# A change to a kernel

A Trainium2 kernel in Tile for eight cores. Each change is traced through the code before it is run; then its result is given, and at the end why.

## The inputs

From the reference program:

~~~python
kernel_name = 'mk_hybrid_d1_jaxref_r8_0e3858'
~~~

The reference program's inputs, by name, type and shape, before any split over the cores:

~~~text
L0_attn_a_hidden_states: bfloat16 [4, 1024, 128]
L0_attn_a_Wq: bfloat16 [128, 128]
L0_attn_a_bq: bfloat16 [128]
L0_attn_a_Wk: bfloat16 [128, 128]
L0_attn_a_bk: bfloat16 [128]
L0_attn_a_Wv: bfloat16 [128, 128]
L0_attn_a_bv: bfloat16 [128]
L0_attn_a_Wo: bfloat16 [128, 128]
L0_attn_a_bo: bfloat16 [128]
L0_attn_b_Wq: bfloat16 [128, 128]
L0_attn_b_bq: bfloat16 [128]
L0_attn_b_Wk: bfloat16 [128, 128]
L0_attn_b_bk: bfloat16 [128]
L0_attn_b_Wv: bfloat16 [128, 128]
L0_attn_b_bv: bfloat16 [128]
L0_attn_b_Wo: bfloat16 [128, 128]
L0_attn_b_bo: bfloat16 [128]
L0_ffn_gate_w: bfloat16 [32, 128]
L0_ffn_gate_bias: bfloat16 [32]
L0_ffn_expert_gate: bfloat16 [32, 64, 128]
L0_ffn_expert_up: bfloat16 [32, 64, 128]
L0_ffn_expert_down: bfloat16 [32, 128, 64]
L0_ffn_shared_gate: bfloat16 [128, 128]
L0_ffn_shared_up: bfloat16 [128, 128]
L0_ffn_shared_down: bfloat16 [128, 128]
~~~

## The kernel

This version passes the check below.

~~~python
from contextlib import ExitStack
import numpy as np
import ml_dtypes
import concourse.bass as bass
import concourse.tile as tile
from concourse import mybir
from concourse.libnrt import (
    PhysicalAddress,
    get_dma_mask_from_physical,
    logical_to_physical_core_id,
)
from concourse.kernels.custom_comms.operand import DstId, remote_transfer
F32 = mybir.dt.float32
F32R = mybir.dt.float32r
BF16 = mybir.dt.bfloat16
F16 = mybir.dt.float16
I32 = mybir.dt.int32
ACT = mybir.ActivationFunctionType
ALU = mybir.AluOpType
AX = mybir.AxisListType
NC = 8
S, E = 1024, 128
OWN = 512
LH, RH = 25, 9
NK = LH + OWN + RH
QB = 86
NB = 6
SCALE = 8.0 ** -0.5
NEG = -1e30
def input_shard_spec():
    return {"L0_attn_a_hidden_states": (("core_a", "core_b"), None, None)}
def _block(b):
    nq = min(QB, OWN - QB * b)
    return nq, nq + LH + RH
def _mask_table():
    m = np.zeros((2, QB, NB, 128), np.float32)
    for hf in range(2):
        for b in range(NB):
            nq, nk = _block(b)
            i = hf * OWN + QB * b + np.arange(nq)[:, None]
            j = hf * OWN + QB * b - LH + np.arange(nk)[None, :]
            cs = i // 10 * 10
            ce = np.minimum(cs + 10, S)
            ok = ((j >= cs) & (j < ce)) | ((j >= i - 25) & (j < cs))
            ok &= (j >= 0) & (j < S)
            m[hf, :nq, b, :nk] = np.where(ok, 0.0, NEG)
    return m.reshape(2, QB, NB * 128).astype(ml_dtypes.bfloat16)
def _const_f32():
    c = np.zeros((128, 144), np.float32)
    c[:, :128] = np.eye(128)
    for j in range(4):
        c[:, 128 + j] = ((np.arange(128) // 8) % 4 == j) * SCALE
    c[:, 132:140] = -0.5
    return c
def kernel(tc, ins, outs):
    nc = tc.nc
    out = outs[0]
    g = lambda k: ins["L0_" + k]
    V, A, P, T = nc.vector, nc.scalar, nc.gpsimd, nc.tensor
    pid = nc.partition_id()
    hf = pid % 2
    x_in = g("attn_a_hidden_states")
    mask_d = nc.inline_tensor(_mask_table(), name="mask_tab")
    cf_d = nc.inline_tensor(_const_f32(), name="const_f32")
    id_d = nc.inline_tensor(np.eye(128).astype(ml_dtypes.bfloat16), name="ident_b16")
    with (
        nc.allow_low_precision(reason="fp16/bf16 operands with fp32 accumulation"),
        nc.allow_non_contiguous_dma(reason="small bias loads"),
        tc.tile_pool(name="const", bufs=1) as cp,
        tc.tile_pool(name="work", bufs=2) as wp,
        tc.tile_pool(name="big", bufs=1) as bp,
        tc.tile_pool(name="dram", bufs=2, space=bass.MemoryType.DRAM) as dp,
        tc.tile_pool(name="ps_s", bufs=2, space=bass.MemoryType.PSUM) as pss,
        tc.tile_pool(name="ps_m", bufs=2, space=bass.MemoryType.PSUM) as psm,
        tc.tile_pool(name="ps_a", bufs=2, space=bass.MemoryType.PSUM) as psa,
        ExitStack() as ctx,
    ):
        xs = bp.tile([128, OWN], F16, name="xs")
        xr = bp.tile([128, OWN], F16, name="xr")
        gas = [bp.tile([128, 8, 2, E], BF16, name=f"ga{hx}") for hx in range(2)]
        xo = cp.tile([128, 4, E], BF16, name="xo")
        nc.sync.dma_start(
            out=xo[:],
            in_=x_in[0, bass.ds(hf * OWN, OWN), :].rearrange("(t p) e -> p t e", p=128),
        )
        xh = cp.tile([LH + RH, E], BF16, name="xh")
        nc.sync.dma_start(out=xh[0:LH], in_=x_in[0, OWN - LH:OWN, :])
        nc.sync.dma_start(out=xh[LH:LH + RH], in_=x_in[0, OWN:OWN + RH, :])
        cf = cp.tile([128, 144], F32, name="cf")
        nc.scalar.dma_start(out=cf[:], in_=cf_d[:, :])
        ident = cf[:, 0:128]
        hms = cf[:, 128:132]
        nhalf = cf[:, 132:140]
        idb = cp.tile([128, 128], BF16, name="idb")
        nc.scalar.dma_start(out=idb[:], in_=id_d[:, :])
        wT, wn = {}, {}
        small = ("attn_a_Wq", "attn_a_Wk", "attn_a_Wv", "attn_a_Wo",
                 "attn_b_Wq", "attn_b_Wk", "attn_b_Wv", "attn_b_Wo",
                 "ffn_shared_gate", "ffn_shared_up", "ffn_shared_down", "ffn_gate_w")
        for i, k in enumerate(small):
            w = cp.tile([g(k).shape[0], 128], BF16, name=k + "_n")
            (nc.scalar if i < 3 else nc.gpsimd).dma_start(out=w[:], in_=g(k)[:, :])
            wn[k] = w
        dperm = dp.tile([16, 128, 2, 64], BF16, name="dperm")
        for s in range(2):
            nc.sync.dma_start(
                out=dperm[:, :, s], in_=g("ffn_expert_down").rearrange("(e s) h i -> s e h i", s=2)[s])
        egT = cp.tile([128, 16, 128], BF16, name="egT")
        nc.sync.dma_start_transpose(
            egT[:].rearrange("p e i -> p (e i)"), g("ffn_expert_gate").rearrange("e i h -> (e i) h"))
        euT = cp.tile([128, 16, 128], BF16, name="euT")
        nc.sync.dma_start_transpose(
            euT[:].rearrange("p e i -> p (e i)"), g("ffn_expert_up").rearrange("e i h -> (e i) h"))
        edT = cp.tile([128, 16, 128], BF16, name="edT")
        nc.sync.dma_start_transpose(
            edT[:].rearrange("p e h -> p (e h)"), dperm[:].rearrange("e h s i -> (e h) (s i)"))
        def transpose_w(keys, dts):
            ps = psm.tile([128, 512], F32, name="m")
            pb = ps[:].bitcast(BF16)
            for i, k in enumerate(keys):
                n = g(k).shape[0]
                T.transpose(pb[:, 128 * i:128 * i + n], wn[k][:], idb[:n, :n])
            for i, (k, dt) in enumerate(zip(keys, dts)):
                n = g(k).shape[0]
                w = cp.tile([128, n], dt, name=k)
                V.tensor_copy(w[:], pb[:, 128 * i:128 * i + n])
                wT[k] = w
        mk = cp.tile([QB, NB, 128], BF16, name="mk")
        nc.scalar.dma_start(
            out=mk[:],
            in_=mask_d[bass.ds(hf, 1), :, :].rearrange("o q (b k) -> (o q) b k", b=NB))
        bcol_b = cp.tile([128, 4], BF16, name="bcol_b")
        for i, k in enumerate(("attn_a_bq", "attn_a_bv", "attn_b_bq", "attn_b_bk")):
            nc.scalar.dma_start(out=bcol_b[:, i:i + 1], in_=g(k)[:].unsqueeze(1))
        bcol = cp.tile([128, 4], F32, name="bcol")
        P.tensor_copy(bcol[:], bcol_b[:])
        brow = cp.tile([128, 3, 128], BF16, name="brow")
        for i, k in enumerate(("attn_a_bo", "attn_b_bo", "attn_b_bv")):
            nc.scalar.dma_start(out=brow[:, i], in_=g(k)[:].unsqueeze(0).to_broadcast([128, 128]))
        gb_b = cp.tile([128, 32], BF16, name="gb_b")
        nc.scalar.dma_start(out=gb_b[:], in_=g("ffn_gate_bias")[:].unsqueeze(0).to_broadcast([128, 32]))
        transpose_w(small[0:4], [F32] * 4)
        transpose_w(small[4:], [BF16] * 3 + [F32] + [BF16] * 3 + [F32])
        sgT, suT, sdT, gw = (wT["ffn_" + k] for k in ("shared_gate", "shared_up", "shared_down", "gate_w"))
        def layernorm(dst, src, n, t):
            st = wp.tile([128, 4, 6], F32, name="ln_st")
            mv = wp.tile([128, 4, 2], F32, name="ln_mv")
            rs = wp.tile([128, 4], F32, name="ln_rs")
            for i in range(t):
                V.bn_stats(st[:n, i], src[:n, i])
            for i in range(t):
                V.bn_aggr(mv[:n, i], st[:n, i])
            P.tensor_scalar(rs[:n, :t], mv[:n, :t, 1], 1e-5, 1.0, ALU.add, ALU.mult)
            rr = wp.tile([128, 4], F32, name="ln_rr")
            P.tensor_tensor(rr[:n, :t], rs[:n, :t], nhalf[:n, :t], ALU.pow)
            for i in range(t):
                V.tensor_scalar(dst[:n, i], src[:n, i], mv[:n, i, 0:1], rr[:n, i:i + 1],
                                ALU.subtract, ALU.mult)
        xl = bp.tile([128, 4, E], F32, name="xl_a")
        layernorm(xl, xo, 128, 4)
        xlh = bp.tile([128, 1, E], F32, name="xl_h")
        layernorm(xlh, xh[:].unsqueeze(1), LH + RH, 1)
        xT = bp.tile([128, NK], F32, name="xT_a")
        ps = psm.tile([128, 512], F32, name="m")
        for t in range(4):
            T.transpose(ps[:, 128 * t:128 * t + 128], xl[:, t], ident)
        V.tensor_copy(xT[:, LH:LH + OWN], ps[:])
        ps = psm.tile([128, 512], F32, name="m")
        T.transpose(ps[:, 0:LH + RH], xlh[:LH + RH, 0], ident[:LH + RH, :LH + RH])
        V.tensor_copy(xT[:, 0:LH], ps[:, 0:LH])
        V.tensor_copy(xT[:, LH + OWN:], ps[:, LH:LH + RH])
        qm = bp.tile([128, 4, OWN], F32, name="qm_a")
        ps = psm.tile([128, 512], F32, name="m")
        T.matmul(ps[:], lhsT=wT["attn_a_Wq"][:], rhs=xT[:, LH:LH + OWN], start=True, stop=True)
        for j in range(4):
            V.tensor_scalar(qm[:, j], ps[:], bcol[:, 0:1], hms[:, j:j + 1], ALU.add, ALU.mult)
        kT = bp.tile([128, NK], F32, name="kT_a")
        ps = psm.tile([128, 512], F32, name="m")
        T.matmul(ps[:], lhsT=wT["attn_a_Wk"][:], rhs=xT[:, 0:512], start=True, stop=True)
        A.copy(kT[:, 0:512], ps[:])
        ps = psm.tile([128, 512], F32, name="m")
        T.matmul(ps[:, 0:NK - 512], lhsT=wT["attn_a_Wk"][:], rhs=xT[:, 512:], start=True, stop=True)
        A.copy(kT[:, 512:], ps[:, 0:NK - 512])
        oT = bp.tile([128, OWN], F32, name="oT_a")
        for b in range(NB):
            nq, nk = _block(b)
            q0 = QB * b
            psv = psa.tile([128, 512], F32, name="a")
            T.matmul(psv[:nk, 0:128], lhsT=xT[:, q0:q0 + nk], rhs=wT["attn_a_Wv"][:], start=True, stop=True)
            vb = wp.tile([128, 16, 10], F32R, name="vb")
            V.tensor_copy(vb[:nk, :, 0:8], psv[:nk, 0:128].rearrange("p (h d) -> p h d", d=8))
            V.tensor_scalar(vb[:nk, :, 8:10], psv[:nk, 0:32].rearrange("p (h d) -> p h d", d=2),
                            0.0, 1.0, ALU.mult, ALU.add)
            pe = wp.tile([128, 4, 4 * QB], F32R, name="pe")
            for gp in range(2):
                sc = pss.tile([128, 2, 512], F32, name="s")
                for j in range(4):
                    for i in range(2):
                        r = 32 * (2 * gp + i)
                        T.matmul(sc[:nk, i, j * nq:(j + 1) * nq],
                                 lhsT=kT[r:r + 32, q0:q0 + nk], rhs=qm[r:r + 32, j, q0:q0 + nq],
                                 start=(j == 0), stop=False, skip_group_check=True)
                for i in range(2):
                    T.matmul(sc[:nk, i, 0:4 * nq], lhsT=mk[:nq, b, 0:nk],
                             rhs=idb[:nq, 0:nq].unsqueeze(1).to_broadcast([nq, 4, nq]),
                             start=False, stop=True, skip_group_check=True)
                A.activation(pe[:nk, 2 * gp:2 * gp + 2, 0:4 * nq], sc[:nk, :, 0:4 * nq], ACT.Exp)
            acc = psa.tile([128, 512], F32, name="a")
            for h in range(16):
                T.matmul(acc[:nq, h * 10:h * 10 + 10],
                         lhsT=pe[:nk, h // 4, (h % 4) * nq:(h % 4 + 1) * nq], rhs=vb[:nk, h, :],
                         start=True, stop=True, skip_group_check=True)
            av = acc[:nq, 0:160].rearrange("p (h d) -> p h d", d=10)
            rc = wp.tile([128, 16, 1], F32, name="rc")
            V.reciprocal(rc[:nq], av[:, :, 8:9])
            o = wp.tile([128, 16, 8], F32, name="o_a")
            V.tensor_tensor(o[:nq], av[:, :, 0:8], rc[:nq].to_broadcast([nq, 16, 8]), ALU.mult)
            pt = psm.tile([128, 512], F32, name="m")
            T.transpose(pt[:, 0:nq], o[:nq].rearrange("p h d -> p (h d)"), ident[:nq, :nq])
            V.tensor_scalar(oT[:, q0:q0 + nq], pt[:, 0:nq], bcol[:, 1:2], None, ALU.add)
        xb = bp.tile([128, 4, E], F32, name="xb")
        P.tensor_tensor(xb[:], xo[:], brow[:, 0:1].to_broadcast([128, 4, 128]), ALU.add)
        x1 = bp.tile([128, 4, E], F32, name="x1")
        for t in range(4):
            ps = psm.tile([128, 512], F32, name="m")
            T.matmul(ps[:, 0:128], lhsT=oT[:, 128 * t:128 * t + 128], rhs=wT["attn_a_Wo"][:],
                     start=True, stop=True)
            V.tensor_tensor(x1[:, t], ps[:, 0:128], xb[:, t], ALU.add)
        cc = ctx.enter_context(tc.collective(
            replica_groups=[list(range(NC))], sems=3, shared_outs=[xr[:], gas[0][:], gas[1][:]]))
        def moe(xin, hx, dst):
            src = xin[:, 2 * hx:2 * hx + 2]
            xl = wp.tile([128, 2, E], F32, name="xl_m")
            layernorm(xl, src, 128, 2)
            ps = psm.tile([128, 512], F32, name="m")
            for t in range(2):
                T.transpose(ps[:, 128 * t:128 * t + 128], xl[:, t], ident)
            xT32 = wp.tile([128, 256], F32, name="xT32")
            V.tensor_copy(xT32[:], ps[:, 0:256])
            xT16 = wp.tile([128, 256], F16, name="xT16")
            A.copy(xT16[:], ps[:, 0:256])
            pl = psm.tile([128, 512], F32, name="m")
            for t in range(2):
                T.matmul(pl[:, 32 * t:32 * t + 32], lhsT=xT32[:, 128 * t:128 * t + 128], rhs=gw[:],
                         start=True, stop=True, skip_group_check=True)
            sco = wp.tile([128, 2, 32], F32, name="sco")
            A.activation(sco[:].rearrange("p t e -> p (t e)"), pl[:, 0:64], ACT.Tanh, scale=0.5)
            V.tensor_scalar(sco[:], sco[:], 0.5, 0.5, ALU.mult, ALU.add)
            ch = wp.tile([128, 2, 32], F32, name="ch")
            V.tensor_tensor(ch[:], sco[:], gb_b[:].unsqueeze(1).to_broadcast([128, 2, 32]), ALU.add)
            mx = wp.tile([128, 2, 4, 8], F32, name="mx")
            for t in range(2):
                for gr in range(4):
                    V.max(mx[:, t, gr], ch[:, t, 8 * gr:8 * gr + 8])
            gs = wp.tile([128, 2, 8], F32, name="gs")
            V.memset(gs[:], -3e38)
            V.tensor_tensor(gs[:, :, 0:4].unsqueeze(3), mx[:, :, :, 0:1], mx[:, :, :, 1:2], ALU.add)
            gm = wp.tile([128, 2, 8], F32, name="gm")
            for t in range(2):
                V.max(gm[:, t], gs[:, t])
            sel = wp.tile([128, 2, 4], F32, name="sel")
            V.tensor_tensor(sel[:], gs[:, :, 0:4], gm[:, :, 1:2].to_broadcast([128, 2, 4]), ALU.is_ge)
            mkd = wp.tile([128, 2, 32], F32, name="mkd")
            V.tensor_tensor(mkd[:].rearrange("p t (g e) -> p (t g) e", g=4),
                            ch[:].rearrange("p t (g e) -> p (t g) e", g=4),
                            sel[:].rearrange("p t g -> p (t g)").unsqueeze(2).to_broadcast([128, 8, 8]),
                            ALU.mult)
            m8 = wp.tile([128, 2, 8], F32, name="m8")
            rep = wp.tile([128, 2, 32], F32, name="rep")
            for t in range(2):
                V.max(m8[:, t], mkd[:, t])
                V.match_replace(rep[:, t], m8[:, t], mkd[:, t], -1e30)
            wk = wp.tile([128, 2, 32], F32, name="wk")
            V.tensor_tensor(wk[:], mkd[:], rep[:], ALU.not_equal)
            V.tensor_tensor(wk[:], wk[:], sco[:], ALU.mult)
            sm = wp.tile([128, 2], F32, name="sm")
            V.tensor_reduce(sm[:], wk[:], axis=AX.X, op=ALU.add)
            V.tensor_scalar(sm[:], sm[:], 1e-20, 0.4, ALU.add, ALU.mult)
            V.reciprocal(sm[:], sm[:])
            pw = psm.tile([128, 512], F32, name="m")
            for t in range(2):
                V.tensor_scalar(wk[:, t], wk[:, t], sm[:, t:t + 1], None, ALU.mult)
                T.transpose(pw[0:32, 128 * t:128 * t + 128], wk[:, t], ident)
            wTs = wp.tile([32, 256], F16, name="wTs")
            V.tensor_copy(wTs[:], pw[0:32, 0:256])
            wd = dp.tile([32, 256], F16, name="wd")
            nc.sync.dma_start(out=wd[:], in_=wTs[:])
            wB = wp.tile([128, 16, 256], F16, name="wB")
            for s in range(2):
                nc.sync.dma_start(
                    out=wB[64 * s:64 * s + 64],
                    in_=wd[:].rearrange('(e s) t -> s e t', s=2)[s].unsqueeze(0).to_broadcast([64, 16, 256]))
            H = wp.tile([128, 17, 256], F16, name="H")
            for pp in range(9):
                sc = pss.tile([128, 2, 512], F32, name="s")
                n = 2 if pp < 8 else 1
                for k, (we, ws) in enumerate(((egT, sgT), (euT, suT))):
                    for i in range(n):
                        lhsT = we[:, 2 * pp + i] if pp < 8 else ws[:]
                        T.matmul(sc[:, k, 256 * i:256 * i + 256], lhsT=lhsT, rhs=xT16[:],
                                 start=True, stop=True, skip_group_check=True)
                a = wp.tile([128, 512], F16, name="silu")
                A.activation(a[:, 0:256 * n], sc[:, 0, 0:256 * n], ACT.Silu)
                if pp < 8:
                    hu = wp.tile([128, 512], F16, name="hu")
                    V.tensor_tensor(hu[:], a[:], sc[:, 1], ALU.mult)
                    eng = P if pp % 2 == 0 else V
                    eng.tensor_tensor(H[:, 2 * pp:2 * pp + 2].rearrange("p a b -> p (a b)"), hu[:],
                                      wB[:, 2 * pp:2 * pp + 2].rearrange("p a b -> p (a b)"), ALU.mult)
                else:
                    V.tensor_tensor(H[:, 16], a[:, 0:256], sc[:, 1, 0:256], ALU.mult)
            for t in range(2):
                acc = psa.tile([128, 512], F32, name="a")
                for pr in (16, *range(16)):
                    T.matmul(acc[:, 0:128], lhsT=H[:, pr, 128 * t:128 * t + 128],
                             rhs=(edT[:, pr] if pr < 16 else sdT[:]), start=(pr == 16), stop=(pr == 15))
                V.tensor_tensor(dst[:, t], acc[:, 0:128], src[:, t], ALU.add)
        x2 = bp.tile([128, 4, E], F32, name="x2")
        for hx in range(2):
            moe(x1, hx, x2[:, 2 * hx:2 * hx + 2])
        xT3 = bp.tile([128, 2, OWN], F16, name="xT3")
        for hx in range(2):
            xl = wp.tile([128, 2, E], F32, name="xl_m")
            layernorm(xl, x2[:, 2 * hx:2 * hx + 2], 128, 2)
            ps = psm.tile([128, 512], F32, name="m")
            for t in range(2):
                T.transpose(ps[:, 128 * t:128 * t + 128], xl[:, t], ident)
            V.tensor_copy(xT3[:, 0, 256 * hx:256 * hx + 256], ps[:, 0:256])
        V.tensor_copy(xs[:], xT3[:, 0])
        for arm in tc.SwitchCoreId([mybir.EngineType.Pool], n=256):
            dst = logical_to_physical_core_id(arm.logical ^ 1, arm.node_id_4, trn_type="TRN2")
            pa = PhysicalAddress.from_phys(dst)
            mask = get_dma_mask_from_physical(arm.pa.phys, dst)
            cc.remote_dma_fused([remote_transfer(
                dst_ids=[DstId(rid=pa.rid, pnc=pa.pnc)], dma_engine_mask=mask,
                remote_sem=cc.sems[0].sem, src=xs[:], dst=xr[:])])
            cc.wait_inc(cc.sems[0], bin(mask).count("1"), acquire=[xr[:]])
        qb = bp.tile([128, 4, OWN], F16, name="qm_b")
        ps = psm.tile([128, 512], F32, name="m")
        T.matmul(ps[:], lhsT=wT["attn_b_Wq"][:], rhs=xT3[:, 0], start=True, stop=True)
        for j in range(4):
            V.tensor_scalar(qb[:, j], ps[:], bcol[:, 2:3], hms[:, j:j + 1], ALU.add, ALU.mult)
        kb = bp.tile([128, 2, OWN], F16, name="kT_b")
        vp = bp.tile([128, 8, 4, 160], F16, name="vp")
        P.memset(vp[:].rearrange("p a b c -> p (a b c)"), 0.0)
        for src_i, xsrc in ((0, xs), (1, xr)):
            ps = psm.tile([128, 512], F32, name="m")
            T.matmul(ps[:], lhsT=wT["attn_b_Wk"][:], rhs=xsrc[:], start=True, stop=True)
            V.tensor_scalar(kb[:, src_i], ps[:], bcol[:, 3:4], None, ALU.add)
            for t in range(4):
                ps = psm.tile([128, 512], F32, name="m")
                T.matmul(ps[:, 0:128], lhsT=xsrc[:, 128 * t:128 * t + 128], rhs=wT["attn_b_Wv"][:],
                         start=True, stop=True)
                V.tensor_tensor(
                    vp[:, 4 * src_i + t].rearrange("p g (j c) -> p g j c", c=40)[:, :, :, 0:8],
                    ps[:, 0:128].rearrange("p (g j d) -> p g j d", g=4, j=4),
                    brow[:, 2].rearrange("p (g j d) -> p g j d", g=4, j=4), ALU.add)
        x2b = bp.tile([128, 4, E], F32, name="x2b")
        P.tensor_tensor(x2b[:], x2[:], brow[:, 1:2].to_broadcast([128, 4, 128]), ALU.add)
        x3 = bp.tile([128, 4, E], F32, name="x3")
        for qh in range(2):
            qs = slice(256 * qh, 256 * qh + 256)
            oacc = psa.tile([128, 512], F32, name="a")
            for kt in range(8):
                si, t = kt // 4, kt % 4
                e = wp.tile([128, 4, 2, 2, 256], BF16, name="e")
                dn = psm.tile([128, 512], F32, name="m")
                for u in range(4):
                    gp, jj = u % 2, u // 2
                    sc = pss.tile([128, 2, 512], F32, name="s")
                    for jx in range(2):
                        for i in range(2):
                            r = 32 * (2 * gp + i)
                            T.matmul(sc[:, i, 256 * jx:256 * jx + 256],
                                     lhsT=kb[r:r + 32, si, 128 * t:128 * t + 128],
                                     rhs=qb[r:r + 32, 2 * jj + jx, qs],
                                     start=True, stop=True, skip_group_check=True)
                    A.activation(e[:, u].rearrange("p i j q -> p i (j q)"), sc[:], ACT.Exp)
                    for i in range(2):
                        for jx in range(2):
                            T.matmul(dn[:, 0:256], lhsT=idb[:], rhs=e[:, u, i, jx],
                                     start=(u == 0 and i == 0 and jx == 0), stop=(u == 3 and i == 1 and jx == 1))
                rcp = wp.tile([128, 256], BF16, name="rcp")
                V.reciprocal(rcp[:], dn[:, 0:256])
                pn = wp.tile([128, 4, 4, 256], F16, name="pn")
                for u in range(4):
                    eng = P if u == 3 else V
                    eng.tensor_tensor(pn[:, u], e[:, u].rearrange("p i j q -> p (i j) q"),
                                      rcp[:].unsqueeze(1).to_broadcast([128, 4, 256]), ALU.mult)
                for u in range(4):
                    gp, jj = u % 2, u // 2
                    for jx in range(2):
                        for i in range(2):
                            gg, j = 2 * gp + i, 2 * jj + jx
                            T.matmul(oacc[32 * gg:32 * gg + 32, 0:256],
                                     lhsT=vp[:, kt, gg, 32 * j:32 * j + 32], rhs=pn[:, u, 2 * i + jx],
                                     start=(kt == 0 and j == 0), stop=(kt == 7 and j == 3),
                                     skip_group_check=True)
            ob = wp.tile([128, 256], F32, name="ob")
            V.tensor_copy(ob[:], oacc[:, 0:256])
            for t in range(2):
                ps = psm.tile([128, 512], F32, name="m")
                T.matmul(ps[:, 0:128], lhsT=ob[:, 128 * t:128 * t + 128], rhs=wT["attn_b_Wo"][:],
                         start=True, stop=True)
                V.tensor_tensor(x3[:, 2 * qh + t], ps[:, 0:128], x2b[:, 2 * qh + t], ALU.add)
        ov = out.rearrange("b (c t p) e -> p (b c) t e", c=2, p=128)
        for hx in range(2):
            y = bp.tile([128, 2, E], BF16, name=f"y{hx}")
            moe(x3, hx, y)
            ga = gas[hx]
            inc = cc.remote_dma_broadcast_einops(ga[:], y[:], remote_sem=cc.sems[1 + hx],
                                                 repeat="R p t e -> S p R t e")
            cc.wait_inc(cc.sems[1 + hx], inc, acquire=[ga[:]])
            for t in range(2):
                nc.sync.dma_start(out=ov[:, :, 2 * hx + t, :], in_=ga[:, :, t, :])
~~~

## The check

Each version is built for the chip and then run in the instruction-level simulator with its race detector on. The run must end, and the outputs must be finite and agree with the reference within bounds. A version can fail by a data race, a semaphore race, a deadlock, NaN or inf, wrong values, a read of memory that it has not written, or a refusal by the build. The simulator fills memory that was never written with NaN and refuses most reads of bytes that still belong to an earlier tile. Tile gives a tile its slot at its first write; tiles of one tag take their slots in the order in which the code first writes them, while other ready work may be reordered; a deadlock over slots is found when the kernel is built.

## Change 1, to the kernel above

~~~diff
--- before.py
+++ after.py
@@ -69,10 +69,11 @@
         tc.tile_pool(name="const", bufs=1) as cp,
         tc.tile_pool(name="work", bufs=2) as wp,
         tc.tile_pool(name="big", bufs=1) as bp,
+        tc.tile_pool(name="rot3", bufs=3) as rp,
         tc.tile_pool(name="dram", bufs=2, space=bass.MemoryType.DRAM) as dp,
-        tc.tile_pool(name="ps_s", bufs=2, space=bass.MemoryType.PSUM) as pss,
-        tc.tile_pool(name="ps_m", bufs=2, space=bass.MemoryType.PSUM) as psm,
-        tc.tile_pool(name="ps_a", bufs=2, space=bass.MemoryType.PSUM) as psa,
+        tc.tile_pool(name="ps_s", bufs=3, space=bass.MemoryType.PSUM) as pss,
+        tc.tile_pool(name="ps_m", bufs=1, space=bass.MemoryType.PSUM) as psm,
+        tc.tile_pool(name="ps_a", bufs=1, space=bass.MemoryType.PSUM) as psa,
         ExitStack() as ctx,
     ):
         xs = bp.tile([128, OWN], F16, name="xs")
@@ -343,66 +344,86 @@
         kb = bp.tile([128, 2, OWN], F16, name="kT_b")
         vp = bp.tile([128, 8, 4, 160], F16, name="vp")
         P.memset(vp[:].rearrange("p a b c -> p (a b c)"), 0.0)
-        for src_i, xsrc in ((0, xs), (1, xr)):
-            ps = psm.tile([128, 512], F32, name="m")
-            T.matmul(ps[:], lhsT=wT["attn_b_Wk"][:], rhs=xsrc[:], start=True, stop=True)
-            V.tensor_scalar(kb[:, src_i], ps[:], bcol[:, 3:4], None, ALU.add)
-            for t in range(4):
-                ps = psm.tile([128, 512], F32, name="m")
-                T.matmul(ps[:, 0:128], lhsT=xsrc[:, 128 * t:128 * t + 128], rhs=wT["attn_b_Wv"][:],
-                         start=True, stop=True)
-                V.tensor_tensor(
-                    vp[:, 4 * src_i + t].rearrange("p g (j c) -> p g j c", c=40)[:, :, :, 0:8],
-                    ps[:, 0:128].rearrange("p (g j d) -> p g j d", g=4, j=4),
-                    brow[:, 2].rearrange("p (g j d) -> p g j d", g=4, j=4), ALU.add)
         x2b = bp.tile([128, 4, E], F32, name="x2b")
         P.tensor_tensor(x2b[:], x2[:], brow[:, 1:2].to_broadcast([128, 4, 128]), ALU.add)
+        def kv(si, xsrc):
+            ps = pss.tile([128, 2, 512], F32, name="s")
+            T.matmul(ps[:, 0], lhsT=wT["attn_b_Wk"][:], rhs=xsrc[:], start=True, stop=True)
+            for t in range(4):
+                T.matmul(ps[:, 1, 128 * t:128 * t + 128], lhsT=xsrc[:, 128 * t:128 * t + 128],
+                         rhs=wT["attn_b_Wv"][:], start=True, stop=True, skip_group_check=True)
+            V.tensor_scalar(kb[:, si], ps[:, 0], bcol[:, 3:4], None, ALU.add)
+            for t in range(4):
+                V.tensor_tensor(
+                    vp[:, 4 * si + t].rearrange("p g (j c) -> p g j c", c=40)[:, :, :, 0:8],
+                    ps[:, 1, 128 * t:128 * t + 128].rearrange("p (g j d) -> p g j d", g=4, j=4),
+                    brow[:, 2].rearrange("p (g j d) -> p g j d", g=4, j=4), ALU.add)
+        units = [(qh, kt) for qh in range(2) for kt in range(8)]
+        NU = len(units)
+        es, ss, dns, pns, oaccs = {}, {}, {}, {}, {}
         x3 = bp.tile([128, 4, E], F32, name="x3")
-        for qh in range(2):
-            qs = slice(256 * qh, 256 * qh + 256)
-            oacc = psa.tile([128, 512], F32, name="a")
-            for kt in range(8):
-                si, t = kt // 4, kt % 4
-                e = wp.tile([128, 4, 2, 2, 256], BF16, name="e")
-                dn = psm.tile([128, 512], F32, name="m")
-                for u in range(4):
-                    gp, jj = u % 2, u // 2
-                    sc = pss.tile([128, 2, 512], F32, name="s")
-                    for jx in range(2):
-                        for i in range(2):
-                            r = 32 * (2 * gp + i)
-                            T.matmul(sc[:, i, 256 * jx:256 * jx + 256],
-                                     lhsT=kb[r:r + 32, si, 128 * t:128 * t + 128],
-                                     rhs=qb[r:r + 32, 2 * jj + jx, qs],
-                                     start=True, stop=True, skip_group_check=True)
-                    A.activation(e[:, u].rearrange("p i j q -> p i (j q)"), sc[:], ACT.Exp)
-                    for i in range(2):
-                        for jx in range(2):
-                            T.matmul(dn[:, 0:256], lhsT=idb[:], rhs=e[:, u, i, jx],
-                                     start=(u == 0 and i == 0 and jx == 0), stop=(u == 3 and i == 1 and jx == 1))
-                rcp = wp.tile([128, 256], BF16, name="rcp")
-                V.reciprocal(rcp[:], dn[:, 0:256])
-                pn = wp.tile([128, 4, 4, 256], F16, name="pn")
+        def qk(m):
+            qh, kt = units[m // 2]
+            p, si, t = m % 2, kt // 4, kt % 4
+            if p == 0:
+                es[m // 2] = rp.tile([128, 2, 2, 2, 2, 256], BF16, name="e")
+            sc = [pss.tile([128, 2, 512], F32, name="s") for _ in range(2)]
+            for jx in range(2):
+                for gg in range(4):
+                    T.matmul(sc[gg // 2][:, gg % 2, 256 * jx:256 * jx + 256],
+                             lhsT=kb[32 * gg:32 * gg + 32, si, 128 * t:128 * t + 128],
+                             rhs=qb[32 * gg:32 * gg + 32, 2 * p + jx, 256 * qh:256 * qh + 256],
+                             start=True, stop=True, skip_group_check=True)
+            for gp in range(2):
+                A.activation(es[m // 2][:, p, gp].rearrange("p i j q -> p i (j q)"), sc[gp][:], ACT.Exp)
+        def den(m):
+            n, p = m // 2, m % 2
+            if p == 0:
+                dns[n] = psm.tile([128, 512], F32, name="m")
+            for i in range(8):
+                gp, gi, jx = i // 4, i // 2 % 2, i % 2
+                T.matmul(dns[n][:, 0:256], lhsT=idb[:], rhs=es[n][:, p, gp, gi, jx],
+                         start=(p == 0 and i == 0), stop=(p == 1 and i == 7))
+            if p == 1:
+                rcp = rp.tile([128, 256], BF16, name="rcp")
+                V.reciprocal(rcp[:], dns[n][:, 0:256])
+                pns[n] = rp.tile([128, 2, 2, 2, 2, 256], F16, name="pn")
                 for u in range(4):
                     eng = P if u == 3 else V
-                    eng.tensor_tensor(pn[:, u], e[:, u].rearrange("p i j q -> p (i j) q"),
+                    eng.tensor_tensor(pns[n][:, u // 2, u % 2].rearrange("p i j q -> p (i j) q"),
+                                      es[n][:, u // 2, u % 2].rearrange("p i j q -> p (i j) q"),
                                       rcp[:].unsqueeze(1).to_broadcast([128, 4, 256]), ALU.mult)
-                for u in range(4):
-                    gp, jj = u % 2, u // 2
-                    for jx in range(2):
-                        for i in range(2):
-                            gg, j = 2 * gp + i, 2 * jj + jx
-                            T.matmul(oacc[32 * gg:32 * gg + 32, 0:256],
-                                     lhsT=vp[:, kt, gg, 32 * j:32 * j + 32], rhs=pn[:, u, 2 * i + jx],
-                                     start=(kt == 0 and j == 0), stop=(kt == 7 and j == 3),
-                                     skip_group_check=True)
-            ob = wp.tile([128, 256], F32, name="ob")
-            V.tensor_copy(ob[:], oacc[:, 0:256])
-            for t in range(2):
+        def pv(n):
+            qh, kt = units[n]
+            if kt == 0:
+                oaccs[qh] = psa.tile([128, 512], F32, name="a")
+            for j in range(4):
+                for gg in range(4):
+                    T.matmul(oaccs[qh][32 * gg:32 * gg + 32, 0:256],
+                             lhsT=vp[:, kt, gg, 32 * j:32 * j + 32], rhs=pns[n][:, j // 2, gg // 2, gg % 2, j % 2],
+                             start=(kt == 0 and j == 0), stop=(kt == 7 and j == 3), skip_group_check=True)
+            if kt == 7:
+                ob = wp.tile([128, 256], F32, name="ob")
+                V.tensor_copy(ob[:], oaccs[qh][:, 0:256])
                 ps = psm.tile([128, 512], F32, name="m")
-                T.matmul(ps[:, 0:128], lhsT=ob[:, 128 * t:128 * t + 128], rhs=wT["attn_b_Wo"][:],
-                         start=True, stop=True)
-                V.tensor_tensor(x3[:, 2 * qh + t], ps[:, 0:128], x2b[:, 2 * qh + t], ALU.add)
+                for t in range(2):
+                    T.matmul(ps[:, 128 * t:128 * t + 128], lhsT=ob[:, 128 * t:128 * t + 128],
+                             rhs=wT["attn_b_Wo"][:], start=True, stop=True, skip_group_check=True)
+                V.tensor_tensor(x3[:, 2 * qh:2 * qh + 2].rearrange("p t e -> p (t e)"), ps[:, 0:256],
+                                x2b[:, 2 * qh:2 * qh + 2].rearrange("p t e -> p (t e)"), ALU.add)
+        with tc.manual_schedule(engines={mybir.EngineType.PE}):
+            kv(0, xs)
+            qk(0)
+            for m in range(2 * NU):
+                if m == 6:
+                    kv(1, xr)
+                if m + 1 < 2 * NU:
+                    qk(m + 1)
+                den(m)
+                if m % 2 == 0 and m >= 4:
+                    pv(m // 2 - 2)
+            pv(NU - 2)
+            pv(NU - 1)
         ov = out.rearrange("b (c t p) e -> p (b c) t e", c=2, p=128)
         for hx in range(2):
             y = bp.tile([128, 2, E], BF16, name=f"y{hx}")
~~~

### Trace

1. The diff, hunk by hunk.
   - Pool header: new SBUF pool `rot3` (bufs=3). `ps_s` goes 2→3, `ps_m` 2→1 and `ps_a` 2→1.
   - Old K/V loop removed. `kv(si, xsrc)` puts K in bank 0 and V in bank 1 of one `s` tile.
   - `units`, `NU` and the dictionaries are added.
   - `qk(m)`: two `s` tiles per half unit, with `e` from `rp`.
   - `den(m)`: denominator in an `m` tile held across two half units, then `rcp` and `pn` from `rp`.
   - `pv(n)`: `oaccs` in tag `a`. At kt 7 come `ob`, one `m` tile `ps`, and the write of `x3`.
   - The driver runs inside `tc.manual_schedule(engines={mybir.EngineType.PE})`.

2. Does PSUM fit? An `s` tile is 2·512·4 = 4096 bytes, two banks. 3·2 + 1 + 1 = 8 banks, and the Trainium skill gives 8 banks per partition. It fits exactly.

3. Does SBUF fit? `e` and `pn` are each 4096 elements of 2 bytes, 8 KiB, and `rcp` is 512 bytes. Three slots take 49.5 KiB. The two slots taken out of `work` held 33 KiB, so growth is 16.5 KiB. A rough total is about 56 KiB in `big`, 24 in `const`, 60 in `work` and 50 in `rot3`. That is near 190 KiB against about 208 usable, not within 5 KiB of the limit.

4. Do the older stages survive one `m` slot and one `a` slot?
   - In attention A, `psv` is read by the two writes of `vb` and is then free. `acc` follows and is freed by `rc` and `o`. `pt` is freed by `oT`.
   - In `moe`, `ps` ends with `A.copy(xT16[:], ps[:, 0:256])`, `pl` ends with the Tanh, and `pw` ends with `wTs`. No `m` tile there needs a second `m` tile before its own last reader.
   - The `acc` of t=0 is freed by the add into `dst` before t=1 needs it.
   These only serialize.

5. Are the operands of `kv` right? `ps[:, 0]` is [128, 512] in one bank. The four V products start their own groups in disjoint 128-column ranges of bank 1. A later `start=True` clears the bits but not the data, and nothing accumulates there, so earlier columns stay. `vp` was zeroed by `P.memset` before the strided writes, and Tile orders the two by overlap. `kv(1, xr)` runs at m=6. The first use of si=1 is kt=4, half unit 8, issued by `qk(8)` at m=7, so the bytes are written first.

6. Do indices agree between producer and consumer? `qk` writes `es[..][:, p, gp]` as (i, j, q), where gg = 2·gp+i and head column j = 2p+jx. `pv` reads `pns[n][:, j // 2, gg // 2, gg % 2, j % 2]`, that is p, gp, i, jx. They match. `den` sums i = 0..7 over gp, gi, jx for both p, 16 products, with start at the first and stop at the last. The multiply by `rcp` runs over all four (p, gp) pairs. Values agree.

7. Do the `rot3` rotations close?
   - `es[3]` is first written by `qk(6)` at m=5. `es[0]` is last read by the multiplies of `den(1)` at m=1.
   - `pns[3]` is first written after `den(7)` at m=7. `pv(0)` at m=4 is the last reader of `pns[0]`.
   In general `pns[n+3]` comes at m=2n+7 and `pv(n)` at m=2n+4. Both close with room.

8. Can the `s` slots lock? Each `qk` needs two of three. Each is released by its Exp, which needs only matmuls already earlier on TensorE plus an `e` slot, available by step 7. `kv(1)` at m=6 takes one after `qk(6)`, and its readers are on V. No cycle there.

9. Does the single `m` slot close over the driver loop?
   - m=0: `den(0)` takes the slot for `dns[0]`.
   - m=1: `den(1)` finishes it and `V.reciprocal(rcp[:], dns[n][:, 0:256])` releases it.
   - m=2: `den(2)` takes it for `dns[1]`, waiting only on that reciprocal.
   - m=4: `den(4)` takes it for `dns[2]`, and `pv(0)` has kt=0 and takes no `m` tile.
   So at every even m the slot is held by a half-finished denominator when `pv` is called. The question is what happens when that `pv` has kt=7.

10. The call `pv(m // 2 - 2)` gives n=7 at m=18. Order in that trip: `qk(19)`, then `den(18)`, then `pv(7)`. `den(18)` has n=9, p=0, so it runs `dns[9] = psm.tile(...)` and its eight matmuls take the only `m` slot. The stop and the reciprocal of `dns[9]` come in `den(19)`, at m=19.
   `pv(7)` has units[7] = (0, 7). It finishes `oaccs[0]`, copies `ob`, then does `ps = psm.tile([128, 512], F32, name="m")` and `T.matmul(ps[:, 128 * t:128 * t + 128], ...)`. The first write of `ps` needs the slot of `dns[9]`.

11. Can anything free it? `dns[9]` is released after its reciprocal, which reads the sum completed by the eight matmuls of `den(19)`. Those are TensorE instructions traced after the `ps` matmul. The block is under `tc.manual_schedule(engines={mybir.EngineType.PE})`. Its body is not printed, but its name and argument say that TensorE's order is the written one. Then the `ps` matmul waits for the release of `dns[9]`, the release waits for `den(19)`, and `den(19)` stands behind the `ps` matmul on the same engine. That is a closed cycle. Without the pinned order, the scheduler could run `den(19)` ahead of the blocked matmul, since `dns[9]` already has its slot.

12. Do the remaining places matter? `pv(15)` runs after the loop, when `dns[15]` was closed by `den(31)`, so its `ps` gets the slot. `oaccs[1]` is first written by `pv(8)` at m=20, after `ob` was to read `oaccs[0]`; that is sound but lies behind the cycle. In `pv` each gg starts its group in its own 32-partition quadrant at j=0, so the clears do not disturb one another.

13. Weighing: layout, indices, bank count and SBUF rotations hold. One fault stands, the `m` slot at m=18. It does not depend on timing, only on TensorE following written order, and it should be met when slots are assigned at build time. The forecast is a deadlock over the `ps_m` slot, with `ps` of `pv(7)` waiting on `dns[9]`. The remaining doubt is the unseen body of `manual_schedule`.

Verdict before the run: it deadlocks (chance of passing: 5 in 100).

### Result

The version deadlocked.

~~~text
concourse.bass_interp.DeadlockException: Deadlock detected!
Tile m_2207 (needed by I-2208, InstMatmult from kernel.py::410) is waiting for a slot of tag 'm' (without tag= or offset=, a tile's tag is its name) of pool 'ps_m' (bufs=1); all of that tag's slots are held by m_2180.
If the tiles on a line above must be live at the same time, raise bufs= for their tag or give some of them another tag.
Core 0, ins I-2209, InstMatmult from kernel.py::410 deadlocked waiting for instruction I-2208, InstMatmult from kernel.py::410 to start in instruction I-2209
Core 0, ins I-2210, InstTensorTensor from kernel.py::412 deadlocked waiting for instruction I-2209, InstMatmult from kernel.py::410 to complete in instruction I-2210
Core 0, ins I-2210, InstTensorTensor from kernel.py::412 deadlocked waiting for instruction I-2208, InstMatmult from kernel.py::410 to complete in instruction I-2210
Core 0, ins I-2214, InstMatmult from kernel.py::373 deadlocked waiting for instruction I-2209, InstMatmult from kernel.py::410 to start in instruction I-2214
Core 0, ins I-2215, InstMatmult from kernel.py::373 deadlocked waiting for instruction I-2214, InstMatmult from kernel.py::373 to start in instruction I-2215
Core 0, ins I-2216, InstMatmult from kernel.py::373 deadlocked waiting for instruction I-2215, InstMatmult from kernel.py::373 to start in instruction I-2216
Core 0, ins I-2218, InstMatmult from kernel.py::373 deadlocked waiting for instruction I-2215, InstMatmult from 
~~~

## Trying a fix

Steps 9 to 11 found this fault: m_2207 is ps of pv(7), I-2208 its first projection matmul, and the holder m_2180 is dns[9]. A repair can give ps a slot outside that held denominator. Tag a frees once ob has read oaccs[0], before oaccs[1] begins.

~~~diff
--- before.py
+++ after.py
@@ -406,5 +406,5 @@
                 ob = wp.tile([128, 256], F32, name="ob")
                 V.tensor_copy(ob[:], oaccs[qh][:, 0:256])
-                ps = psm.tile([128, 512], F32, name="m")
+                ps = psa.tile([128, 512], F32, name="a")
                 for t in range(2):
                     T.matmul(ps[:, 128 * t:128 * t + 128], lhsT=ob[:, 128 * t:128 * t + 128],
~~~

Tag m then serves only denominators inside the driver, each closed by its reciprocal before the next opens. In tag a the order is oaccs[0], ps, oaccs[1], ps; each needs only earlier TensorE work and a VectorE read. PSUM stays at 8 banks. The new wait is pv(8) on the x3 addition, which needs only ps and x2b. A second fault hidden behind the build-time deadlock remains possible, but the printed indices and rotations agree. Chance of passing: 91 in 100.

The patched version passed the check.

The passed check confirms that, with `ps` in tag `a`, the driver finishes without a deadlock, a detected race or wrong values; it was not run on a chip. The patch cures the fault for the check and keeps every part of the change. It gives up one overlap: the first matmul of `pv(8)` waits for the addition into `x3`. Calling `pv` before `den(m)` is another place to mend, untested.

## Why change 1 failed

The rule is from the message: a tile waits while every slot of its tag is held. With TensorE kept in written order, the matmuls that finish the holder cannot pass the one that waits. Before the change, `ps_m` had two slots, and `V.reciprocal(rcp[:], dn[:, 0:256])` was the last use of each `dn` and stood before the output projection, so no half-finished denominator was held there.

On a chip. The build stops while the instructions are being ordered, so no program exists and nothing reaches a chip.

The trace in hindsight. The forecast of a deadlock was right, by the true cause. Steps 9 to 11 decided it, and their count holds. The bank sum of 8 in step 2 and the `rot3` 49.5 KiB in step 3 also hold. Step 3's totals for `big`, `const` and `work` are estimates; the patched version leaves the SBUF pools unchanged and passed, so the fit is settled. Step 11 rested on the unprinted body of `manual_schedule`; the start-to-start waits in the message support its reading. The pass of the patched version bears out, for the simulator, what steps 4 to 8 conclude.

To carry over. Where an engine's order is pinned, check at the first write of each tile who holds the slots of its tag. If every slot is held, and the release of each holder needs an instruction that stands behind that write on the pinned engine, the kernel deadlocks. Fewer slots, or a tile kept open across trips of a loop, make this more likely.
